# A change to a kernel

A Trainium2 kernel in raw Bass. Each change is traced through the code before it is run; then its result is given, and at the end why.

## The inputs

From the reference program:

~~~python
kernel_name = 'mk_recurrent_d1_jaxref_r4_087aae'
_drawn_inputs = setup_inputs
def setup_inputs(seed: int=0):
    np.random.seed(seed)
    _w = jnp.asarray
    def _L0_attn_setup():
        import jax, jax.numpy as jnp
        import numpy as np
        import math
        EPS_LN = 1e-05
        SCALE = 16.0
        def layer_norm(x, g):
            mean = jnp.mean(x, axis=-1, keepdims=True)
            var = jnp.var(x, axis=-1, keepdims=True)
            return (x - mean) * jax.lax.rsqrt(var + EPS_LN) * g
        def l2norm(t):
            n = jnp.linalg.norm(t, axis=-1, keepdims=True)
            return t / jnp.maximum(n, 1e-12)
        key = jax.random.key(seed)
        ks = jax.random.split(key, 4)
        b, n, dim, h, dh = (4, 512, 256, 8, 64)
        inner = h * dh
        x = jax.random.normal(ks[0], (b, n, dim), dtype=jnp.float32)
        Wq = jax.random.normal(ks[1], (dim, inner), dtype=jnp.float32) * dim ** (-0.5)
        Wkv = jax.random.normal(ks[2], (dim, 2 * dh), dtype=jnp.float32) * dim ** (-0.5)
        Wout = jax.random.normal(ks[3], (inner, dim), dtype=jnp.float32) * inner ** (-0.5)
        norm_g = jnp.ones((dim,), dtype=jnp.float32)
        out_norm_g = jnp.ones((dim,), dtype=jnp.float32)
        return {'x': x, 'norm_g': norm_g, 'Wq': Wq, 'Wkv': Wkv, 'Wout': Wout, 'out_norm_g': out_norm_g}
    _L0_attn_in = _L0_attn_setup()
    def _L0_ffn_setup():
        import jax, jax.numpy as jnp
        import numpy as np
        TOP_K = 2
        CAP_FACTOR = 1.25
        def _gelu(x):
            return 0.5 * x * (1.0 + jnp.tanh(jnp.sqrt(2.0 / jnp.pi) * (x + 0.044715 * x ** 3)))
        key = jax.random.key(seed)
        ks = jax.random.split(key, 6)
        B, S, D, F, E = (4, 512, 256, 1024, 8)
        return {'hidden_states': jax.random.normal(ks[0], (B, S, D), dtype=jnp.float32), 'wr': jax.random.normal(ks[1], (E, D), dtype=jnp.float32) * 0.02, 'w1': jax.random.normal(ks[2], (E, D, F), dtype=jnp.float32) * 0.02, 'b1': jnp.zeros((E, F), dtype=jnp.float32), 'w2': jax.random.normal(ks[3], (E, F, D), dtype=jnp.float32) * 0.02, 'b2': jnp.zeros((E, D), dtype=jnp.float32)}
    _L0_ffn_in = _L0_ffn_setup()
    _d = {'L0_attn_x': _L0_attn_in['x'], 'L0_attn_norm_g': _L0_attn_in['norm_g'], 'L0_attn_Wq': _L0_attn_in['Wq'], 'L0_attn_Wkv': _L0_attn_in['Wkv'], 'L0_attn_Wout': _L0_attn_in['Wout'], 'L0_attn_out_norm_g': _L0_attn_in['out_norm_g'], 'L0_ffn_wr': _L0_ffn_in['wr'], 'L0_ffn_w1': _L0_ffn_in['w1'], 'L0_ffn_b1': _L0_ffn_in['b1'], 'L0_ffn_w2': _L0_ffn_in['w2'], 'L0_ffn_b2': _L0_ffn_in['b2']}
    _x0 = _d['L0_attn_x']
    _d['L0_attn_x'] = jax.random.normal(jax.random.fold_in(jax.random.key(seed), 1), (4, 2048, 256), dtype=_x0.dtype)
    del _x0
    return _d
def setup_inputs(seed=0):
    import zlib
    import numpy as np
    out = dict(_drawn_inputs(seed))
    spreads = {'L0_attn_norm_g': (1.0, 0.583),
     'L0_attn_out_norm_g': (1.0, 0.6),
     'L0_ffn_b1': (0.0, 0.573),
     'L0_ffn_b2': (0.0, 0.1)}
    factors = {}
    for name, (base, spread) in spreads.items():
        noise = np.random.default_rng([zlib.crc32(name.encode()), seed]).standard_normal(out[name].shape)
        drawn = base * np.exp(spread * noise) if base else spread * noise
        out[name] = jnp.asarray(drawn.astype(out[name].dtype))
    for name, factor in factors.items():
        out[name] = (out[name] * factor).astype(out[name].dtype)
    return out
~~~

## The kernel

This version passes the check below. Parts that the changes do not touch are left out, as marked.

~~~python
from contextlib import ExitStack
import numpy as np
import concourse.bass as bass
from concourse import mybir
F32 = mybir.dt.float32
F16 = mybir.dt.float16
BF16 = mybir.dt.bfloat16
I32 = mybir.dt.int32
ALU = mybir.AluOpType
ACT = mybir.ActivationFunctionType
AX = mybir.AxisListType.X
P = 128
GT = 4
# ... lines 14 to 21 left out
class Queue:
    def __init__(self, engine):
        self.engine, self.passed = engine, {}
    def wait_ge(self, sem, value):
        if value > self.passed.get(id(sem), 0):
            self.engine.wait_ge(sem, value)
            self.passed[id(sem)] = value
# ... lines 29 to 31 left out
    def at(self, slot):
        while self.now < slot:
            yield
# ... lines 35 to 39 left out
class Ring:
    def __init__(self, banks):
        self.banks = [(b, None) for b in banks]
    def take(self, sem, value):
        bank, free = self.banks.pop(0)
        self.banks.append((bank, (sem, value)))
        return bank, free
def build_program(nc, x, norm_g, Wq, Wkv, Wout, out_norm_g, wr, w1, b1, w2, b2, out):
    B, S, D = x.shape
    INNER = Wq.shape[1]
    DH = Wkv.shape[1] // 2
    H = INNER // DH
    E, _, F = w1.shape
    T = B * S
    NT = T // P
    GP = GT * P
    NG = NT // GT
    BG = S // GP
    KB = S // P
    DC = D // P
# ... lines 60 to 71 left out
    CUT = (XG + 1) * STEPS + BEHIND
# ... lines 73 to 93 left out
    xn_turned, k_turned, q_turned, o_turned_rows = [
# ... lines 95 to 113 left out
    weighed_in = [[] for _ in slots]
    for at, (kind, a, b) in enumerate(slots):
        if kind == "att":
            place["scores", a] = at
            if b is not None:
                place["weigh", b] = at - b % 2
                weighed_in[at - b % 2].append(b)
        else:
            place[kind, a, b] = at
    def first_step(g):
        return STEPS * g + (BEHIND if g > XG else 0)
    def steps_to(g):
        return first_step(g) + STEPS + BEHIND
# ... lines 127 to 135 stand in the diff
    BY_PE = (XG, NG - 1)
    O_SPLIT, O_TURN, O_PROJECT = [], [], []
    for t in range(NT):
        g, j = divmod(t, GT)
        if g in BY_PE:
            at = experts_at + 4 * j if g == XG else place["post", 0, 0] + 1 + 6 * j
            O_SPLIT.append(at + 1)
# ... lines 143 to 153 stand in the diff
    SCATTER_AT = R_AT + 44
    W_AT = [R_AT + 46, R_AT + 62] + [place["hidden", NQ * (e - 1), 0] + 14 for e in range(2, E)]
    def by_pe(t_id):
        return GT * sum(g < t_id // GT for g in BY_PE) + (t_id % GT if t_id // GT in BY_PE else 0)
    def halves(n):
        late = n >= CUT
        for i in range(2):
            at = n - BEHIND * i - (CUT if late else 0)
            if 0 <= at < (NG - XG - 1 if late else XG + 1) * STEPS:
                g, rest = divmod(at, STEPS)
                yield i, g + (XG + 1 if late else 0), 2 * (rest // KB) + i, rest % KB
    def columns(n):
        active = [i for i, _, _, _ in halves(n)]
        return slice(active[0] * BANK, (active[-1] + 1) * BANK)
    def last_step(hh):
        g, h = divmod(hh, H)
        return first_step(g) + h // 2 * KB + KB - 1 + BEHIND * (h % 2)
    with ExitStack() as ctx:
        def sb(name, shape, dt):
            return ctx.enter_context(nc.sbuf_tensor(name, shape, dt))
        def sem(name):
            return ctx.enter_context(nc.semaphore(name))
# ... lines 176 to 183 left out
        banks = [ctx.enter_context(nc.psum_tensor(f"bank{i}", [P, BANK], F32)) for i in range(4)]
# ... lines 185 to 188 left out
        ident16 = sb("ident16", [P, P], F16)
# ... lines 190 to 212 left out
        s_hl = [sb(f"s_hl{i}", [P, GT, 2, D], F16) for i in range(2)]
# ... lines 214 to 216 left out
        xT_out = sb("xT_out", [P, 2 * DC, GP], F16)
# ... lines 218 to 222 left out
        khl = sb("khl", [P, GT, 2, 2, DH], F16)
# ... lines 224 to 226 left out
        qhl = sb("qhl", [P, H // 2, 2, 2, DH], F16)
        q_his, q_los = qhl[:, :, 0, :, :], qhl[:, :, 1, :, :]
        xT = sb("xT", [P, 2 * DC, S], F16)
        kT = [sb(f"kT{i}", [P, 2, S], F16) for i in range(2)]
        vhl_row = [sb(f"vhl{i}", [P, KB * VW], BF16) for i in range(2)]
        vhl = [v[:, :].rearrange("p (k w) -> p k w", k=KB) for v in vhl_row]
        qT = [sb(f"qT{i}", [P, H, GP], F16) for i in range(2)]
# ... lines 234 to 264 left out
        def xT_of(g):
            return xT[:, :, g * GP:(g + 1) * GP] if g < BG else xT_out[:, :, :]
# ... lines 267 to 275 left out
        m1, m2, best_key, dd, den, _, pk, kk = [vecs[:, i * NT:(i + 1) * NT] for i in range(8)]
        trash = [trash_v[:, k * NT:(k + 1) * NT] for k in range(TOP_K)]
        mask16 = work(w2_hl[1], 4)[3].bitcast(BF16).rearrange("p t e -> p (t e)")[:, 0:NT * E]
        small_loaded, g_loaded, out_g_loaded = sem("small_loaded"), sem("g_loaded"), sem("out_g_loaded")
        pool_const, dve_const = sem("pool_const"), sem("dve_const")
        small_turned, small_copied = sem("small_turned"), sem("small_copied")
        raw_loaded = [sem(f"raw_loaded{i}") for i in range(2)]
        wr_split, wr_left, zero_made = sem("wr_split"), sem("wr_left"), sem("zero_made")
        weights_hi, weights_lo = sem("weights_hi"), sem("weights_lo")
# ... lines 285 to 300 stand in the diff
        o_hi, o_lo, o_turned, oT_copied, oT_loaded, o_projected, o_stat, o_aggr, o_var, o_rstd = [
            sem(n) for n in ("o_hi", "o_lo", "o_turned", "oT_copied", "oT_loaded", "o_projected", "o_stat", "o_aggr",
                             "o_var", "o_rstd")]
        o_stored = [sem(f"o_stored{i}") for i in range(2)]
        s_ready = sem("s_ready")
        s_moved = [sem(f"s_moved{i}") for i in range(3)]
        routed, route_iota, route_exp, route_counted = [sem(n) for n in (
            "routed", "route_iota", "route_exp", "route_counted")]
        rows_zeroed = sem("rows_zeroed")
        rows_loaded, rows_scattered = [[sem(f"{n}{i}") for i in range(4)] for n in ("rows_loaded", "rows_scattered")]
        b2_loaded = [sem(f"b2_loaded{i}") for i in range(2)]
        xgT_loaded = [sem(f"xgT_loaded{i}") for i in range(2)]
        hidden, gelued, h_cast, h_rest = [sem(n) for n in ("hidden", "gelued", "h_cast", "h_rest")]
        expert_out, y_done = sem("expert_out"), sem("y_done")
        y_stored = [sem(f"y_stored{i}") for i in range(2)]
        c_loaded = [sem(f"c_loaded{i}") for i in range(2)]
        y_gathered = [sem(f"y_gathered{i}") for i in range(2)]
        x_again_loaded = [sem(f"x_again_loaded{i}") for i in range(2)]
        out_stored = [sem(f"out_stored{i}") for i in range(2)]
        f_first, f_both, c_tanh, c_silu, c_times, c_added = [sem(n) for n in (
# ... lines 321 to 352 left out
        where = {}
        N_ROUTE = {"prefer": 1, "base_row": 2, "trash0": 3, "trash1": 4, "gap": 16, "mask": 18, "total": 22,
# ... lines 355 to 357 left out
        def _(engine):
            pe, clock = Queue(engine), Clock()
            side = Ring(lent + side_banks)
            def small_transposes():
                bank, _ = side.take(small_copied, 2)
                where["small"] = bank
                pe.wait_ge(small_loaded, 32)
                pe.wait_ge(pool_const, 2)
                for c in range(DC):
                    nc.tensor.transpose(bank[:, c * E:(c + 1) * E], wr_sb[:, c * P:(c + 1) * P], ident32[0:E, 0:E])
                nc.tensor.transpose(bank[:, 64:64 + E * FC], b1_sb[:, :],
                                    ident32[0:E * FC, 0:E * FC]).then_inc(small_turned, 1)
# ... lines 370 to 381 stand in the diff
                        for c in range(DC):
                            at = j * 3 * E
                            t = nc.tensor.matmul(bank[:, at:at + parts * E], X[:, kind * DC + c, j * P:(j + 1) * P],
                                                 wr_parts[:, c, 0:parts, :].rearrange("p k e -> p (k e)"),
                                                 start=(j == 0 and kind == 0 and c == 0),
                                                 stop=(kind == 1 and c == DC - 1), skip_group_check=True)
                t.then_inc(s_scored, 1)
            def route():
                for k, (kind, weights) in enumerate((("total", onesb), ("counted", upto))):
                    yield from clock.at(R_AT + 20 + 3 * k)
                    bank, free = side.take(routed, N_ROUTE[kind])
                    where["route", k] = bank
                    if free:
                        pe.wait_ge(*free)
                    pe.wait_ge(dve_const, 4)
                    pe.wait_ge(routed, N_ROUTE["mask"])
                    nc.tensor.matmul(bank[:, :], weights[:, :], mask16, start=True, stop=True
# ... lines 399 to 405 stand in the diff
                gi = g % BG
                yield from clock.at(KV_AT[g])
                bank, free = side.take(kv_copied, GT * (g + 1))
                where["kv", g] = bank
                if free:
                    pe.wait_ge(*free)
                await_xT(g)
                pe.wait_ge(weights_lo, parts_to[0])
                for j in range(GT):
                    at = gi * GP + j * P
                    n = 0
                    for kind, w in ((0, wkv_hi), (0, wkv_lo), (1, wkv_hi)):
                        for c in range(DC):
                            t = nc.tensor.matmul(bank[:, j * W:(j + 1) * W], xT[:, kind * DC + c, at:at + P],
                                                 w[:, c, :], start=(j == 0 and n == 0), stop=(n == 3 * DC - 1),
# ... lines 421 to 426 stand in the diff
                yield from clock.at(Q_AT[t_id])
                bank, free = side.take(q_squared, t_id + 1)
                where["q", t_id] = bank
                if free:
                    pe.wait_ge(*free)
                await_xT(g)
                pe.wait_ge(weights_lo, parts_to[1])
                n = 0
                for kind, w in ((0, wq_hi), (0, wq_lo), (1, wq_hi)):
                    for c in range(DC):
                        t = nc.tensor.matmul(bank, xT[:, kind * DC + c, at:at + P], w[:, c, :],
# ... lines 438 to 443 stand in the diff
                if g in BY_PE:
                    turned = oT
                    yield from clock.at(O_TURN[t_id])
                    bank, free = side.take(oT_copied, by_pe(t_id) + 1)
                    where["oT", t_id] = bank
                    if free:
                        pe.wait_ge(*free)
                    pe.wait_ge(o_lo, t_id + 1)
                    pe.wait_ge(dve_const, 4)
                    view = bank.bitcast(BF16)
                    for k in range(2):
                        for c in range(IC):
                            cols = slice(c * P, (c + 1) * P)
                            part = o_rest[:, cols] if k else att_top[g % 2][:, j, cols, 1]
                            t = nc.tensor.transpose(view[:, (k * IC + c) * P:(k * IC + c + 1) * P], part,
                                                    identb[:, :])
                    t.then_inc(o_turned, 1)
                yield from clock.at(O_PROJECT[t_id])
                bank, free = side.take(s_ready, t_id + 1)
                where["o", t_id] = bank
                if free:
                    pe.wait_ge(*free)
# ... lines 466 to 471 left out
                for kind, at in ((0, 0), (0, D), (IC, 0)):
                    for c in range(IC):
                        t = nc.tensor.matmul(bank[:, 0:D], turned[:, kind + c, :], wo_hl[:, c, at:at + D],
                                             start=(n == 0), stop=(n == 3 * IC - 1))
# ... lines 476 to 484 stand in the diff
                for k_part, q_part in ((0, 0), (0, 1), (1, 0)):
                    for i, g, h, kb in halves(n):
                        into, keys = pairs[n % 2][:, i * BANK:(i + 1) * BANK], slice(kb * P, (kb + 1) * P)
                        rows = slice(i * DH, (i + 1) * DH)
                        t = nc.tensor.matmul(into, kT[g // BG % 2][rows, k_part, keys],
                                             qT[g % 2][rows, h // 2 * 2 + q_part, :],
                                             start=(k_part + q_part == 0), stop=(k_part == 1))
                t.then_inc(scored, 1)
            def weigh(n, turn):
# ... lines 494 to 501 left out
                for i, g, h, kb in halves(n):
                    b, hh = g // BG, g * H + h
                    V, bank = vhl[b % 2], acc_banks[hh % 3]
                    pe.wait_ge(v_split, BG * b + kb // GT + 1)
# ... lines 506 to 528 left out
            def first_layer(fg, f):
# ... lines 530 to 533 left out
                pe.wait_ge(xgT_loaded[fg % 2], 16 * 2 * DC * (fg // 2 + 1))
# ... lines 535 to 543 left out
            def second_layer(fg, j):
# ... lines 545 to 547 left out
                pe.wait_ge(divided, (XG + 1) * H)
# ... lines 549 to 556 left out
            def main(kind, a, b):
                if kind == "att":
                    if a == 0:
                        for bank, free in side.banks:
                            if free and any(bank is lent_bank for lent_bank in lent):
                                pe.wait_ge(*free)
# ... lines 563 to 579 left out
        def _(engine):
            act, clock = Queue(engine), Clock()
            def cast(o, i):
                return nc.scalar.activation(o, i, ACT.Copy)
            def small_copies():
                bank = where["small"]
                act.wait_ge(small_turned, 1)
                cast(wrT[:, :, :], bank[:, 0:DC * E].rearrange("p (c n) -> p c n", c=DC)).then_inc(small_copied, 1)
                cast(b1T[:, :], bank[:, 64:64 + E * FC]).then_inc(small_copied, 1)
                yield
            def weights(p):
# ... lines 591 to 596 left out
                for (a, b), hi, _, scale in piece_parts(p):
                    if scale is None:
                        cast(hi, shaped(raw[p % 2][:, a:b], hi)).then_inc(weights_hi, 1)
# ... lines 600 to 602 left out
            def statistics(g):
                i = g % 2
                xs = x_of(g)
                yield from clock.at(S_AT[g] + S_NORM[g])
                act.wait_ge(s_shift, g + 1)
                for j in range(GT):
                    if j == 2 and g >= BG:
                        yield
                    nc.scalar.activation(xs[:, j, :], xs[:, j, :], ACT.Identity, scale=rstd[:, g, 0, j:j + 1],
# ... lines 612 to 619 stand in the diff
                nc.scalar.activation(pk, dd, ACT.Exp).then_inc(route_exp, 1)
            def prepare_kv(g):
                yield from clock.at(KV_AT[g])
                act.wait_ge(kv_projected, g + 1)
                act.wait_ge(k_scaled, g)
                act.wait_ge(v_split, g)
                act.wait_ge(s_rstd, g + 1)
# ... lines 627 to 632 stand in the diff
                bank = where["q", t_id]
                act.wait_ge(q_projected, t_id + 1)
                act.wait_ge(q_scaled, t_id)
                act.wait_ge(s_rstd, g + 1)
                nc.scalar.activation(q_f[:, :, :].rearrange("p h n -> p (h n)"), bank, ACT.Copy,
                                     scale=rstd[:, g, 1, j:j + 1]).then_inc(q_copied, 1)
                act.wait_ge(q_lo, t_id)
                nc.scalar.activation(q_n[:, :, :].rearrange("p h n -> p (h n)"), bank, ACT.Square,
# ... lines 641 to 648 stand in the diff
                    yield from clock.at(O_TURN[t_id])
                    act.wait_ge(o_turned, by_pe(t_id) + 1)
                    act.wait_ge(o_projected, t_id)
                    for i in range(2):
                        act.wait_ge(o_stored[i], 16 * ((t_id - by_pe(t_id)) // 2))
                    cast(oT, where["oT", t_id].bitcast(BF16).rearrange(
                        "p (k c) -> p k c", k=2 * IC)).then_inc(oT_copied, 1)
                else:
                    u = t_id - by_pe(t_id)
                    yield from clock.at(O_SPLIT[t_id])
                    act.wait_ge(divided, H * (g + 1))
                    act.wait_ge(o_stored[u % 2], 16 * (u // 2))
                    act.wait_ge(o_projected, GT * (XG + 1) if g > XG else 0)
                    cast(o_hl[u % 2][:, 0, :], att_top[g % 2][:, j, :, 1]).then_inc(o_hi, 1)
# ... lines 663 to 674 left out
            def exponent(n):
                act.wait_ge(scored, n + 1)
# ... lines 677 to 682 left out
            def gelu(fg, f):
# ... lines 684 to 692 left out
                cast(h_hi[fg % 2][:, f, :], h_f32[k % 2]).then_inc(h_cast, 1)
# ... lines 694 to 704 left out
        def _(engine):
            dve, clock = Queue(engine), Clock()
            def constants():
                nc.vector.memset(minus_half[:, :], -0.5).then_inc(dve_const, 1)
                nc.vector.memset(h_f32[0], 0.0).then_inc(zero_made, 1)
                nc.vector.memset(onesb[:, :], 1.0).then_inc(dve_const, 1)
                dve.wait_ge(pool_const, 2)
                nc.vector.tensor_copy(ident16[:, :], ident32[:, :]).then_inc(dve_const, 1)
                nc.vector.tensor_copy(identb[:, :], ident32[:, :]).then_inc(dve_const, 1)
# ... lines 714 to 733 left out
            def statistics(g):
# ... lines 735 to 738 left out
                else:
                    dve.wait_ge(s_loaded, 16 * (g - BG + 1))
# ... lines 741 to 760 left out
                dve.wait_ge(s_normed, GT * g)
# ... lines 762 to 764 left out
                dve.wait_ge(s_hi, g + 1)
                nc.vector.tensor_tensor(s_hl[g % 2][:, :, 1, :], xs[:, :, :], s_hl[g % 2][:, :, 0, :],
                                        ALU.subtract).then_inc(s_lo, 1)
# ... lines 768 to 886 left out
            def prepare_kv(g):
                b, gi = divmod(g, BG)
# ... lines 889 to 892 left out
                dve.wait_ge(k_lo, g)
                nc.vector.tensor_tensor(k_n[:, :, :], k_f, k_f, ALU.mult).then_inc(k_sq, 1)
                if b >= 2:
                    dve.wait_ge(weighed, steps_to(BG * (b - 1) - 1))
# ... lines 897 to 906 left out
                                        ALU.mult, ALU.max).then_inc(k_var, 1)
                yield from clock.at(KV_AT[g] + 5)
                dve.wait_ge(k_rstd, g + 1)
                nc.vector.tensor_tensor(k_n[:, :, :], k_f, k_small[:, 2, :].unsqueeze(2).to_broadcast([P, GT, DH]),
# ... lines 911 to 917 stand in the diff
                                        ALU.subtract).then_inc(k_lo, 1)
            def prepare_q(t_id):
                yield from clock.at(Q_AT[t_id] + 1)
                dve.wait_ge(q_squared, t_id + 1)
                nc.vector.tensor_reduce(q_small[:, 0, :], q_n[:, :, :], AX, ALU.add).then_inc(q_sum, 1)
                dve.wait_ge(q_sum, t_id + 1)
                nc.vector.tensor_scalar(q_small[:, 1, :], q_small[:, 0, :], SCALE ** 2 / (SCALE ** 3),
                                        MIN_NORM ** 2 / SCALE ** 3, ALU.mult, ALU.max).then_inc(q_var, 1)
                yield from clock.at(Q_AT[t_id] + (5 if t_id < GT else 4))
                dve.wait_ge(q_rstd, t_id + 1)
                nc.vector.tensor_tensor(q_n[:, :, :], q_f[:, :, :],
                                        q_small[:, 2, :].unsqueeze(2).to_broadcast([P, H, DH]),
                                        ALU.mult).then_inc(q_scaled, 1)
                yield from clock.at(Q_AT[t_id] + (7 if t_id < GT else 8))
                dve.wait_ge(q_hi, t_id + 1)
                nc.vector.tensor_tensor(q_los, q_n[:, :, :].rearrange("p (a b) n -> p a b n", b=2), q_his,
                                        ALU.subtract).then_inc(q_lo, 1)
            def project_out(t_id):
# ... lines 936 to 938 left out
                dve.wait_ge(divided, H * (g + 1))
# ... lines 940 to 992 left out
            def divide(hh):
# ... lines 994 to 1000 left out
                if h == 0:
                    dve.wait_ge(o_projected, GT * (g - 1))
                    dve.wait_ge(s_hi, BG)
# ... lines 1004 to 1043 left out
        def _(engine):
            pool, clock = Queue(engine), Clock()
            def constants():
                nc.gpsimd.memset(ident32[:, :], 0.0).then_inc(pool_const, 1)
                pool.wait_ge(pool_const, 1)
                nc.gpsimd.affine_select(out=ident32[:, :], in_=ident32[:, :], compare_op=ALU.not_equal, fill=1.0,
                                        base=0, pattern=[[-1, P]], channel_multiplier=1).then_inc(pool_const, 1)
# ... lines 1051 to 1057 left out
            def statistics(g):
                yield from clock.at(S_AT[g] + (3 if g >= BG else 0))
                pool.wait_ge(dve_const, 1)
# ... lines 1061 to 1063 left out
            def route():
                yield from clock.at(R_AT)
                nc.gpsimd.iota(iota_i, [[0, NT], [-1, E]], base=E, channel_multiplier=0).then_inc(route_iota, 1)
                pool.wait_ge(routed, N_ROUTE["prefer"])
                nc.gpsimd.iota(iota_i, [[0, NT], [CAP, E]], base=0, channel_multiplier=0).then_inc(route_iota, 1)
                ii = iota_i.rearrange("p t e -> p (t e)")[:, 0:NT]
                yield
                for k in range(TOP_K):
                    pool.wait_ge(routed, N_ROUTE["trash0"] if k else N_ROUTE["base_row"])
                    nc.gpsimd.iota(ii, [[P, NT]], base=ROWS + k * T, channel_multiplier=1).then_inc(route_iota, 1)
# ... lines 1074 to 1088 left out
            def prepare_q(t_id):
                yield from clock.at(Q_AT[t_id] + 2)
                pool.wait_ge(q_var, t_id + 1)
                power(q_small[:, 2, :], q_small[:, 1, :], H).then_inc(q_rstd, 1)
# ... lines 1093 to 1114 left out
        def _(engine):
            sp, clock = Queue(engine), Clock()
# ... lines 1117 to 1124 left out
            def weights(p):
                yield from clock.at(PIECE_AT[p] - 3)
                if p >= 2:
                    sp.wait_ge(weights_lo, parts_to[p - 2])
# ... lines 1129 to 1131 left out
            def bias(e):
                yield from clock.at(max(W_AT[e], place["weigh", CUT - 1] + 1))
                sp.wait_ge(weighed, CUT)
                sp.wait_ge(y_done, GT * NQ * (e - 1))
                nc.sync.dma_start(b2_rows[e % 2], b2[e].partition_broadcast(P)).then_inc(b2_loaded[e % 2], 16)
            def statistics(g):
                if 0 < g < BG:
                    yield from clock.at((0, 0, 1, 2)[g])
                    nc.sync.dma_start(early_x[g], x_groups[g]).then_inc(early_loaded[g], 16)
                elif g >= BG:
                    yield from clock.at(S_AT[g] - 4)
                    if g > BG:
                        sp.wait_ge(s_lo, g)
                    nc.sync.dma_start(x_of(g)[:, :, :], x_groups[g]).then_inc(s_loaded, 16)
                yield from clock.at(S_AT[g] + S_STORE[g])
                sp.wait_ge(s_lo, g + 1)
# ... lines 1148 to 1176 stand in the diff
                    nc.sync.dma_start(kT[b % 2][:, k, gi * GP:(gi + 1) * GP], k_turned[g, :, k * P:(k + 1) * P],
# ... lines 1178 to 1195 stand in the diff
                nc.sync.dma_start(zeroed_rows[i], h_f32[0].bitcast(F16)).then_inc(rows_zeroed, 16)
            def move_rows(t):
                i = t % 4
                yield from clock.at(SCATTER_AT + 2 * t - 6)
                for k in range(2):
                    sp.wait_ge(s_stored[k], 16 * NG // 2)
                sp.wait_ge(s_scored, NG)
                sp.wait_ge(rows_scattered[i], 16 * TOP_K * (t // 4))
                nc.sync.dma_start(moving[i], xn_tiles[t]).then_inc(rows_loaded[i], 16)
            def load_routed(fg):
                yield from clock.at(max(SCATTER_AT + 2 * NT, O_PROJECT[XG * GT - 1]) + 8 if fg < 2 else
                                    place["hidden", fg - 2, FC - 1])
                for i in range(4):
                    sp.wait_ge(rows_scattered[i], 16 * TOP_K * NT // 4)
                sp.wait_ge(o_projected, XG * GT)
                sp.wait_ge(hidden, FC * (fg - 1))
# ... lines 1212 to 1214 left out
            def project_out(t_id):
                g, j = divmod(t_id, GT)
                if g not in BY_PE:
                    u = t_id - by_pe(t_id)
                    yield from clock.at(O_SPLIT[t_id] + 2)
                    sp.wait_ge(o_hi, u + 1)
                    sp.wait_ge(o_lo, t_id + 1)
                    nc.sync.dma_start(o_tiles[t_id], o_hl[u % 2][:, :, :].rearrange("p k n -> p (k n)")
                                      ).then_inc(o_stored[u % 2], 16)
                    if j == GT - 1:
                        yield from clock.at(O_TURN[t_id])
                        for i in range(2):
                            sp.wait_ge(o_stored[i], 16 * (u + 1) // 2)
# ... lines 1228 to 1231 left out
                if t_id < EARLY:
                    sp.wait_ge(s_ready, t_id + 1)
                    nc.sync.dma_start(attn_tiles[t_id], s_rows[t_id % 3][:, :]).then_inc(s_moved[t_id % 3], 16)
            def store_rows(fg):
                yield from clock.at(place["second", fg, GT - 1] + 1)
                sp.wait_ge(y_done, GT * (fg + 1))
                nc.sync.dma_start(expert_groups[fg], yout[fg % 2]
                                  ).then_inc(y_stored[fg % 2], 16)
            def combine(t_id):
                i = C_SEQ[t_id]
                yield from clock.at(C_AT[t_id])
                sp.wait_ge(expert_out, FG * GT)
                if t_id < EARLY:
                    sp.wait_ge(s_moved[t_id % 3], 16 * (t_id // 3 + 1))
                    if t_id >= 2:
                        sp.wait_ge(c_times, C_SEQ[t_id - 2] + 1)
                    nc.sync.dma_start(c_rows[t_id % 2], attn_tiles[t_id]).then_inc(c_loaded[t_id % 2], 16)
                sp.wait_ge(c_added, i - 1)
                nc.sync.dma_start(x_again[i % 2], x_tiles[t_id]).then_inc(x_again_loaded[i % 2], 16)
                yield from clock.at(C_AT[t_id] + 16)
                sp.wait_ge(c_added, i + 1)
# ... lines 1253 to 1260 left out
            for i in range(2):
                sp.wait_ge(out_stored[i], 16 * NT // 2)
_INS = ["L0_attn_x", "L0_attn_norm_g", "L0_attn_Wq", "L0_attn_Wkv", "L0_attn_Wout", "L0_attn_out_norm_g",
        "L0_ffn_wr", "L0_ffn_w1", "L0_ffn_b1", "L0_ffn_w2", "L0_ffn_b2"]
def kernel(**inputs):
# ... lines 1266 to 1269 left out
    for name in _INS:
        a = np.ascontiguousarray(inputs[name])
        arrays[f"in_{name}"] = a
        args.append(nc.dram_tensor(f"in_{name}", a.shape, mybir.dt.from_np(a.dtype), kind="ExternalInput").ap())
    shape = arrays["in_L0_attn_x"].shape
    args.append(nc.dram_tensor("out_0", shape, F32, kind="ExternalOutput").ap())
# ... lines 1276 to 1278 left out
~~~

## The check

Each version is built for the chip and then run in the instruction-level simulator with its race detector on. The run must end, and the outputs must be finite and agree with the reference within bounds. A version can fail by a data race, a semaphore race, a deadlock, NaN or inf, wrong values, a read of memory that it has not written, or a refusal by the build. The simulator fills memory that was never written with NaN and refuses most reads of bytes that still belong to an earlier tile.

## Change 1, to the kernel above

~~~diff
--- before.py
+++ after.py
@@ -127,9 +127,10 @@
     base = [place["scores", first_step(g)] for g in range(NG)]
     S_AT = [3 * g for g in range(BG)] + [base[0] + 24 * (g - BG) - 1 for g in range(BG, NG)]
     S_SHIFT, S_NORM, S_HI, S_LO, S_STORE, S_TURN, S_LOGITS = [
-        [early] * BG + [late] * (NG - BG) for early, late in ((3, 5), (4, 7), (5, 9), (6, 11), (7, 12), (9, 15), (12, 26))]
+        [early] * BG + [late] * (NG - BG) for early, late in ((3, 5), (4, 7), (5, 9), (6, 11), (9, 12), (9, 15), (12, 26))]
     KV_AT = [12 + 6 * g for g in range(BG)]
     KV_AT += [base[g - BG] + 38 for g in range(BG, NG)]
+    EARLY_K_TURN, EARLY_Q_TURN = 9, 11
     Q_AT = [12 + 6 * j for j in range(GT)]
     for t in range(GT, NT):
         Q_AT.append(max(base[0] + 1, base[t // GT - 1] + 16 * (t % GT) - 2))
@@ -143,11 +144,11 @@
             O_TURN.append(at + 4)
             O_PROJECT.append(at + 7)
         else:
-            O_SPLIT.append(base[g + 1] + 12 + 4 * j)
-            O_TURN.append(base[g + 1] + 30)
-            O_PROJECT.append(base[g + 1] + 35 + 8 * j)
+            O_SPLIT.append(base[g + 1] + 11 + 3 * j)
+            O_TURN.append(base[g + 1] + 24)
+            O_PROJECT.append(base[g + 1] + 36 + 8 * j)
     C_AT = [base[XG + 1] + 20 + 13 * t if t < EARLY else O_SPLIT[t] + 8 if t // GT in BY_PE else
-            base[t // GT + 1] + 33 + 12 * (t % GT) for t in range(NT)]
+            base[t // GT + 1] + 34 + 12 * (t % GT) for t in range(NT)]
     C_ORDER = sorted(range(NT), key=lambda t: C_AT[t])
     C_SEQ = {t: i for i, t in enumerate(C_ORDER)}
     R_AT = S_AT[-1] + S_LOGITS[-1] + 2
@@ -285,16 +286,19 @@
         s_loaded, s_stat, s_aggr, s_var, s_inv, s_var2, s_rstd, s_shift = [sem(n) for n in (
             "s_loaded", "s_stat", "s_aggr", "s_var", "s_inv", "s_var2", "s_rstd", "s_shift")]
         early_loaded = [sem(f"early_loaded{g}") for g in range(BG)]
-        s_normed, s_hi, s_lo, x_turned, s_scored, s_logits = [sem(n) for n in (
-            "s_normed", "s_hi", "s_lo", "x_turned", "s_scored", "s_logits")]
+        s_normed, s_hi, s_lo, s_turned, s_turned_copied, x_turned, s_scored, s_logits = [sem(n) for n in (
+            "s_normed", "s_hi", "s_lo", "s_turned", "s_turned_copied", "x_turned", "s_scored", "s_logits")]
         s_stored = [sem(f"s_stored{i}") for i in range(2)]
         xT_loaded, kv_projected, kv_copied = [sem(n) for n in ("xT_loaded", "kv_projected", "kv_copied")]
+        k_turned_early, kT_copied, q_turned_early, qT_copied = [
+            sem(n) for n in ("k_turned_early", "kT_copied", "q_turned_early", "qT_copied")]
         v_hi, v_split, k_sq, k_sum, k_var, k_rstd, k_scaled, k_hi, k_lo, k_stored, kT_loaded = [
             sem(n) for n in ("v_hi", "v_split", "k_sq", "k_sum", "k_var", "k_rstd", "k_scaled", "k_hi", "k_lo",
                              "k_stored", "kT_loaded")]
-        q_projected, q_copied, q_squared, q_sum, q_var, q_rstd, q_scaled, q_hi, q_lo, q_stored, qT_loaded = [
+        q_projected, q_copied, q_squared, q_sum, q_var, q_rstd, q_scaled, q_hi, q_lo, q_stored = [
             sem(n) for n in ("q_projected", "q_copied", "q_squared", "q_sum", "q_var", "q_rstd", "q_scaled",
-                             "q_hi", "q_lo", "q_stored", "qT_loaded")]
+                             "q_hi", "q_lo", "q_stored")]
+        qT_loaded = [sem(f"qT_loaded{i}") for i in range(H // 2)]
         scored, exped, lowed, half_weighed, weighed = [sem(n) for n in (
             "scored", "exped", "lowed", "half_weighed", "weighed")]
         head_inv, divided = sem("head_inv"), sem("divided")
@@ -370,12 +374,33 @@
                 yield
             def statistics(g):
                 X = xT_of(g)
+                for half in range(2 if g < BG else 0):
+                    yield from clock.at(S_AT[g] + S_TURN[g] + half)
+                    bank, free = side.take(s_turned_copied, 2 * g + half + 1)
+                    where["xT", g, half] = bank
+                    if free:
+                        pe.wait_ge(*free)
+                    pe.wait_ge(s_lo, g + 1)
+                    pe.wait_ge(dve_const, 4)
+                    view = bank.bitcast(F16)
+                    n = 0
+                    for k in range(2):
+                        for c in range(DC):
+                            for j in range(2):
+                                t = nc.tensor.transpose(view[:, n * P:(n + 1) * P],
+                                                        s_hl[g % 2][:, 2 * half + j, k, c * P:(c + 1) * P],
+                                                        ident16[:, :])
+                                n += 1
+                    t.then_inc(s_turned, 1)
                 yield from clock.at(S_AT[g] + S_LOGITS[g])
                 bank, free = side.take(s_logits, g + 1)
                 where["logits", g] = bank
                 if free:
                     pe.wait_ge(*free)
-                pe.wait_ge(x_turned, 16 * 2 * DC * (g + 1))
+                if g < BG:
+                    pe.wait_ge(s_turned_copied, 2 * (g + 1))
+                else:
+                    pe.wait_ge(x_turned, 16 * 2 * DC * (g - BG + 1))
                 pe.wait_ge(wr_split, 3)
                 for j in range(GT):
                     for kind, parts in ((0, 3), (1, 2)):
@@ -399,7 +424,7 @@
                                      ).then_inc(route_counted, 1)
             def await_xT(g):
                 if g < BG:
-                    pe.wait_ge(x_turned, 16 * 2 * DC * (g + 1))
+                    pe.wait_ge(s_turned_copied, 2 * (g + 1))
                 else:
                     pe.wait_ge(xT_loaded, 16 * 2 * DC * (g - BG + 1))
             def prepare_kv(g):
@@ -421,6 +446,19 @@
                                                  skip_group_check=True)
                             n += 1
                 t.then_inc(kv_projected, 1)
+                if g < BG:
+                    yield from clock.at(KV_AT[g] + EARLY_K_TURN)
+                    bank, free = side.take(kT_copied, g + 1)
+                    where["kT", g] = bank
+                    if free:
+                        pe.wait_ge(*free)
+                    pe.wait_ge(k_lo, g + 1)
+                    view = bank.bitcast(F16)
+                    for k in range(2):
+                        for j in range(GT):
+                            t = nc.tensor.transpose(view[:, (k * GT + j) * P:(k * GT + j + 1) * P],
+                                                    khl[:, j, k, :, :].rearrange("p a b -> p (a b)"), ident16[:, :])
+                    t.then_inc(k_turned_early, 1)
             def prepare_q(t_id):
                 g, j = divmod(t_id, GT)
                 at = (g % BG) * GP + j * P
@@ -438,6 +476,19 @@
                                              start=(n == 0), stop=(n == 3 * DC - 1))
                         n += 1
                 t.then_inc(q_projected, 1)
+                if t_id < GT:
+                    yield from clock.at(Q_AT[t_id] + EARLY_Q_TURN)
+                    bank, free = side.take(qT_copied, t_id + 1)
+                    where["qT", t_id] = bank
+                    if free:
+                        pe.wait_ge(*free)
+                    pe.wait_ge(q_lo, t_id + 1)
+                    view = bank.bitcast(F16)
+                    for h in range(H):
+                        t = nc.tensor.transpose(view[:, h * P:(h + 1) * P],
+                                                qhl[:, h // 2, h % 2, :, :].rearrange("p a b -> p (a b)"),
+                                                ident16[:, :])
+                    t.then_inc(q_turned_early, 1)
             def project_out(t_id):
                 g, j = divmod(t_id, GT)
                 turned = oT_group[g % 2][:, :, j * P:(j + 1) * P]
@@ -476,9 +527,15 @@
                         n += 1
                 t.then_inc(o_projected, 1)
             def scores(n):
-                for _, g, _, kb in halves(n):
-                    pe.wait_ge(qT_loaded, 16 * H * (g + 1))
-                    pe.wait_ge(kT_loaded, 16 * 2 * (BG * (g // BG) + kb // GT + 1))
+                for _, g, h, kb in halves(n):
+                    if g == 0:
+                        pe.wait_ge(qT_copied, GT)
+                    else:
+                        pe.wait_ge(qT_loaded[h // 2], 16 * 2 * g)
+                    if g < BG:
+                        pe.wait_ge(kT_copied, kb // GT + 1)
+                    else:
+                        pe.wait_ge(kT_loaded, 16 * 2 * (BG * (g // BG - 1) + kb // GT + 1))
                 if n == CUT:
                     pe.wait_ge(gelued, FG * FC)
                 pe.wait_ge(exped, n - 1)
@@ -612,8 +669,15 @@
                                          bias=shift[:, j:j + 1]).then_inc(s_normed, 1)
                 yield from clock.at(S_AT[g] + S_HI[g])
                 act.wait_ge(s_normed, GT * (g + 1))
+                act.wait_ge(s_turned, 2 * min(g - 1, BG))
                 act.wait_ge(s_stored[i], 16 * (g // 2))
                 cast(s_hl[i][:, :, 0, :], x_of(g)[:, :, :]).then_inc(s_hi, 1)
+                for half in range(2 if g < BG else 0):
+                    yield from clock.at(S_AT[g] + S_TURN[g] + half)
+                    act.wait_ge(s_turned, 2 * g + half + 1)
+                    cast(xT_of(g)[:, :, half * 2 * P:(half + 1) * 2 * P],
+                         where["xT", g, half].bitcast(F16).rearrange("p (k c) -> p k c", k=2 * DC)
+                         ).then_inc(s_turned_copied, 1)
             def route():
                 yield from clock.at(R_AT + 13)
                 act.wait_ge(routed, N_ROUTE["gap"])
@@ -627,6 +691,11 @@
                 for j in range(GT):
                     nc.scalar.activation(kv_f[:, j, :], where["kv", g][:, j * W:(j + 1) * W], ACT.Copy,
                                          scale=rstd[:, g, 1, j:j + 1]).then_inc(kv_copied, 1)
+                if g < BG:
+                    yield from clock.at(KV_AT[g] + EARLY_K_TURN)
+                    act.wait_ge(k_turned_early, g + 1)
+                    cast(kT[0][:, :, g * GP:(g + 1) * GP], where["kT", g].bitcast(F16).rearrange(
+                        "p (k c) -> p k c", k=2)).then_inc(kT_copied, 1)
             def prepare_q(t_id):
                 g, j = divmod(t_id, GT)
                 yield from clock.at(Q_AT[t_id])
@@ -641,8 +710,14 @@
                                      scale=rstd[:, g, 1, j:j + 1]).then_inc(q_squared, 1)
                 yield from clock.at(Q_AT[t_id] + 6)
                 act.wait_ge(q_scaled, t_id + 1)
-                act.wait_ge(q_stored, 16 * t_id)
+                act.wait_ge(q_turned_early, min(t_id, GT))
+                act.wait_ge(q_stored, 16 * (t_id - GT) if t_id > GT else 0)
                 cast(q_his, q_n[:, :, :].rearrange("p (a b) n -> p a b n", b=2)).then_inc(q_hi, 1)
+                if t_id < GT:
+                    yield from clock.at(Q_AT[t_id] + EARLY_Q_TURN)
+                    act.wait_ge(q_turned_early, t_id + 1)
+                    cast(qT[0][:, :, j * P:(j + 1) * P], where["qT", t_id].bitcast(F16).rearrange(
+                        "p (h c) -> p h c", h=H)).then_inc(qT_copied, 1)
             def project_out(t_id):
                 g, j = divmod(t_id, GT)
                 if g in BY_PE:
@@ -911,7 +986,8 @@
                                         ALU.mult).then_inc(k_scaled, 1)
                 twice = k_n[:, :, :].unsqueeze(2).to_broadcast([P, GT, 2, DH])
                 dve.wait_ge(k_scaled, g + 1)
-                dve.wait_ge(k_stored, 16 * g)
+                dve.wait_ge(k_turned_early, min(g, BG))
+                dve.wait_ge(k_stored, 16 * (g - BG) if g > BG else 0)
                 nc.vector.tensor_copy(khl[:, :, 0, :, :], twice).then_inc(k_hi, 1)
                 dve.wait_ge(k_hi, g + 1)
                 nc.vector.tensor_tensor(khl[:, :, 1, :, :], twice, khl[:, :, 0, :, :],
@@ -1148,29 +1224,32 @@
                 nc.sync.dma_start(xn_groups[g], s_hl[g % 2][:, :, :, :].rearrange("p j k d -> p j (k d)")
                                   ).then_inc(s_stored[g % 2], 16)
                 yield from clock.at(S_AT[g] + S_TURN[g])
+                if g < BG:
+                    return
                 sp.wait_ge(s_stored[g % 2], 16 * (g // 2 + 1))
                 if g > BG:
                     sp.wait_ge(s_scored, g)
                 for k in range(2 * DC):
-                    nc.sync.dma_start(xT_of(g)[:, k, :], xn_turned[g, :, k * P:(k + 1) * P],
+                    nc.sync.dma_start(xT_out[:, k, :], xn_turned[g, :, k * P:(k + 1) * P],
                                       transpose=True).then_inc(x_turned, 16)
             def prepare_kv(g):
                 b, gi = divmod(g, BG)
-                if g >= BG:
-                    yield from clock.at(KV_AT[g] - 14)
-                    sp.wait_ge(s_stored[g % 2], 16 * (g // 2 + 1))
-                    sp.wait_ge(q_projected, GT * (g - BG + 1))
-                    sp.wait_ge(kv_projected, g)
-                    sp.wait_ge(s_scored, BG)
-                    for k in range(2 * DC):
-                        nc.sync.dma_start(xT[:, k, gi * GP:(gi + 1) * GP], xn_turned[g, :, k * P:(k + 1) * P],
-                                          transpose=True).then_inc(xT_loaded, 16)
+                if g < BG:
+                    return
+                yield from clock.at(KV_AT[g] - 22)
+                sp.wait_ge(s_stored[g % 2], 16 * (g // 2 + 1))
+                sp.wait_ge(q_projected, GT * (g - BG + 1))
+                sp.wait_ge(kv_projected, g)
+                sp.wait_ge(s_scored, BG)
+                for k in range(2 * DC):
+                    nc.sync.dma_start(xT[:, k, gi * GP:(gi + 1) * GP], xn_turned[g, :, k * P:(k + 1) * P],
+                                      transpose=True).then_inc(xT_loaded, 16)
                 yield from clock.at(KV_AT[g] + 7)
                 sp.wait_ge(k_lo, g + 1)
                 nc.sync.dma_start(k_groups[g], khl[:, :, :, :, :].rearrange("p j k a b -> p j (k a b)")
                                   ).then_inc(k_stored, 16)
                 yield from clock.at(KV_AT[g] + 10)
-                sp.wait_ge(k_stored, 16 * (g + 1))
+                sp.wait_ge(k_stored, 16 * (g - BG + 1))
                 if b >= 2:
                     sp.wait_ge(scored, steps_to(BG * (b - 1) - 1))
                 for k in range(2):
@@ -1178,18 +1257,21 @@
                                       transpose=True).then_inc(kT_loaded, 16)
             def prepare_q(t_id):
                 g, j = divmod(t_id, GT)
+                if g == 0:
+                    return
                 yield from clock.at(Q_AT[t_id] + 9)
                 sp.wait_ge(q_lo, t_id + 1)
                 nc.sync.dma_start(q_tiles[t_id], qhl[:, :, :, :, :].rearrange("p a k b n -> p (a k b n)")
                                   ).then_inc(q_stored, 16)
                 if j == GT - 1:
                     yield from clock.at(Q_AT[t_id] + 12)
-                    sp.wait_ge(q_stored, 16 * GT * (g + 1))
+                    sp.wait_ge(q_stored, 16 * GT * g)
                     if g >= 2:
                         sp.wait_ge(scored, steps_to(g - 2))
+                    sp.wait_ge(scored, first_step(g - 1) + (H // 2 - 1) * KB + 1)
                     for k in range(H):
                         nc.sync.dma_start(qT[g % 2][:, k, :], q_turned[g, :, k * P:(k + 1) * P],
-                                          transpose=True).then_inc(qT_loaded, 16)
+                                          transpose=True).then_inc(qT_loaded[k // 2], 16)
             def zero_rows(i):
                 yield from clock.at(base[0] + 3 * i)
                 sp.wait_ge(zero_made, 1)
~~~

### Trace

1. Hunks in order.
   - Schedule: early `S_STORE` 7→9; `EARLY_K_TURN, EARLY_Q_TURN = 9, 11`; `O_SPLIT`, `O_TURN`, `O_PROJECT` and `C_AT` move.
   - Semaphores: adds `s_turned`, `s_turned_copied`, `k_turned_early`, `kT_copied`, `q_turned_early`, `qT_copied`; `qT_loaded` becomes four.
   - PE: early transposes of `s_hl`, `khl` and `qhl` into side banks; new waits in logits, `await_xT` and `scores`.
   - ACT: copies from those banks into `xT`, `kT[0]`, `qT[0]`; guards on `s_hl` and `qhl`.
   - DVE: guard on `khl`.
   - SP: early k and q stores and early transposing loads go; counts shift; the xT load moves from `KV_AT - 14` to `- 22`; a `scored` wait is added.

2. Sizes: S=2048, D=256, so BG=4, KB=16, DC=2, H=8, NG=16, NT=64, GP=512. `S_AT` is 0, 3, 6, 9; the early `KV_AT` and `Q_AT` are 12, 18, 24, 30.

3. Does the x transpose fit, and is its layout right? `n` runs 0..7, giving 1024 F16 columns, 2048 bytes, one bank. The order k, c, j places chunk k*DC+c at column 256*(k*DC+c), with j at 0 or 128. ACT reads `"p (k c)"` with k=4 and c=256 into columns half*256 onward. Logits read `kind * DC + c` at `j * P`, which matches. Source and `ident16` are both F16. The Trainium skill's PSUM page says a 2-byte transpose writes aligned pairs correctly at unit step and even runs, which these are.

4. Are its sources ready and protected? PE waits `s_lo >= g+1`, and `dve_const >= 4` covers `ident16`. Reuse of `s_hl`: `act.wait_ge(s_turned, 2 * min(g - 1, BG))` gives no wait for g=0 and 1, 2 for g=2 (group 0 turned), 4 for g=3, 6 for g=4 (group 2, same buffer), and 8 for g=5 (group 3). The store guard `s_stored[i]` remains, so the transposes and the store of the old contents are both covered.

5. Can these waits cycle? For g=3, ACT `s_hi` at slot 14 needs `s_turned` 4, issued by PE at slots 12 and 13. PE's q(0) at slot 12 waits on weights; ACT already waited at slot 12 for `q_projected` 1 before the change, so no weight cast it needs could sit behind that. ACT copies of group 1 stand at 12 and 13, and logits(3) at slot 21 needs copies issued by slot 19. The order runs forward.

6. K transposes: eight 128-column pieces at `(k * GT + j) * P` fill 1024 columns. ACT splits k=2, c=512 into `kT[0][:, :, g*512:]`. The old DRAM row was `(k a b)` and chunk k was turned, so the contents agree. PE waits `k_lo >= g+1`. Next writer: `k_turned_early >= min(g, BG)`; g=1 waits 1, g=4 waits 4, and g=5 also waits `k_stored >= 16`, the store of group 4. All reads of `khl` are covered.

7. Q transposes: piece h reads `qhl[:, h // 2, h % 2]`; the old row order was a, k, b, n, so chunk h is the same. The copy splits 8 by 128 into `qT[0]` columns j*128. `scores` reads `h // 2 * 2 + q_part`, matching. Rewrite guard: t=1 waits 1, t=4 waits 4, t=5 waits `q_stored >= 16`, t=63 waits 16*59. SP then waits `16 * GT * g`: 64 for g=1, 960 for g=15, exactly the tiles stored.

8. Within the early q chain: tile 0's q_lo is at DVE slot 19, PE turns at 23, ACT copies at 23, ACT writes q_hi(1) at 24. The same six-slot spacing leads to 41 for tile 3. No tile's rewrite precedes its turn in any queue.

9. Side banks: each new take names the ACT copy that ends the tenancy, and `free` is awaited before the transpose. `main` at a==0 waits the `free` of lent banks. The copies wait for a `t.then_inc` on the last transpose; the skill's TensorE page says matmuls complete in program order, so that one increment covers the group.

10. Could `scores(0)` precede the turn at slot 41 on PE? It waits `qT_copied >= 4`, so that would hang if `base[0]` were at or below 41. The lines that build `slots` are left out. The printed lines do not decide it; the former q load stood at slot 42 on SP, which hints that the lead-in is long enough.

11. Can `qT_loaded` be met by another group's increments? Each semaphore gets two DMAs of 16 per group, and `scores` waits 32*g. For g=2, SP first waits `scored >= first_step(1) + 49`. Step first_step(1)+48 has rest//KB = 3 and waited `qT_loaded[3] >= 32`; pairs 0 to 2 were awaited at steps +0, +16, +32. Group 1's increments are therefore all observed before group 2 issues. The same holds after CUT, since `first_step(XG+1)` equals CUT. Closed.

12. Does that wait hang SP? It stands at slot base[g-1]+58. The experts sit between attention steps CUT-1 and CUT, as `n == CUT` waits all gelus and `bias` waits `weighed` CUT. Within a group the steps look consecutive, putting the awaited step near base[g-1]+48, behind nothing SP issues later.

13. qT and kT reuse: group 2 into `qT[0]` waits `scored >= steps_to(0)`, and those scores waited for the ACT copies. Batch 2 into `kT[0]` waits scores through group 3. `kT_loaded` for b=1 begins at 32 with kb//GT=0, matching the dropped four groups.

14. `x_turned`: g=4 waits 64, g=15 waits 768; SP issues four loads per group from g=4. The earlier xT load for g=4 is at base[0]+16, after its store at base[0]+11; it waits `s_stored` for that store, and `q_projected` 4, `kv_projected` 4 and `s_scored` 4, which are all readers of the old columns. For g=5, q_projected 8 comes from base[0]+46, before base[0]+80.

15. O schedule: stores at O_SPLIT+2 reach base+22, before O_TURN at base+24. Buffer u+2 is cast at +17, after its store was issued at +13. C_AT and O_PROJECT both move by one. DVE waits `divided` in `project_out`, while `divide` also runs on DVE; whether `divide` of the last head is issued before the earlier split depends on lines left out.

16. Forecast: counts, layouts and reuse guards agree. The riskiest new access is the shared-count read of `qT`, closed by the added `scored` wait. Remaining doubt lies in unseen slot placement: the turn at 41 and the split at base+11, either of which would show as a hang. The printed lines support a pass.

Verdict before the run: it passes the check (chance of passing: 75 in 100).

### Result

The version passed the check. It also gave the right result on a Trainium2 chip.

## Why change 1 passed

A near version failed with a semaphore race:

~~~text
SemaphoreRace: PE (I-3853) waits for semaphore $164 qT_loaded >= 32, which can be met by SP (I-82056) (incremented it to 16), SP (I-82057) (incremented it to 32) and also by SP (I-82061) (incremented it to 96), SP (I-82062) (incremented it to 112): on hardware the wait may pass after either.
~~~

From that version to this one:

~~~diff
--- before.py
+++ after.py
@@ -296,7 +296,8 @@
             sem(n) for n in ("v_hi", "v_split", "k_sq", "k_sum", "k_var", "k_rstd", "k_scaled", "k_hi", "k_lo",
                              "k_stored", "kT_loaded")]
-        q_projected, q_copied, q_squared, q_sum, q_var, q_rstd, q_scaled, q_hi, q_lo, q_stored, qT_loaded = [
+        q_projected, q_copied, q_squared, q_sum, q_var, q_rstd, q_scaled, q_hi, q_lo, q_stored = [
             sem(n) for n in ("q_projected", "q_copied", "q_squared", "q_sum", "q_var", "q_rstd", "q_scaled",
-                             "q_hi", "q_lo", "q_stored", "qT_loaded")]
+                             "q_hi", "q_lo", "q_stored")]
+        qT_loaded = [sem(f"qT_loaded{i}") for i in range(H // 2)]
         scored, exped, lowed, half_weighed, weighed = [sem(n) for n in (
             "scored", "exped", "lowed", "half_weighed", "weighed")]
@@ -531,5 +532,5 @@
                         pe.wait_ge(qT_copied, GT)
                     else:
-                        pe.wait_ge(qT_loaded, 16 * (H * (g - 1) + 2 * (h // 2 + 1)))
+                        pe.wait_ge(qT_loaded[h // 2], 16 * 2 * g)
                     if g < BG:
                         pe.wait_ge(kT_copied, kb // GT + 1)
@@ -1268,7 +1269,8 @@
                     if g >= 2:
                         sp.wait_ge(scored, steps_to(g - 2))
+                    sp.wait_ge(scored, first_step(g - 1) + (H // 2 - 1) * KB + 1)
                     for k in range(H):
                         nc.sync.dma_start(qT[g % 2][:, k, :], q_turned[g, :, k * P:(k + 1) * P],
-                                          transpose=True).then_inc(qT_loaded, 16)
+                                          transpose=True).then_inc(qT_loaded[k // 2], 16)
             def zero_rows(i):
                 yield from clock.at(base[0] + 3 * i)
~~~

The place most easily broken is the split of the q loads over semaphores. `scores` for g ≥ 1 wants only one head pair's two parts, so it waits for part of a group's eight transposing loads. With one counter that wait was `16 * (H * (g - 1) + 2 * (h // 2 + 1))`: for g=1, h // 2 = 0 it is 32. All eight loads raise the same `qT_loaded` and nothing orders their completions, so 32 can come from loads other than the pair's. The message says this: I-82056 and I-82057 can meet the wait, and so can I-82061 and I-82062.

Here `qT_loaded[k // 2]` gets exactly two increments of 16 per group and the wait is `16 * 2 * g`, the full total through group g. Both loads of the pair must have landed.

Across groups, `sp.wait_ge(scored, first_step(g - 1) + (H // 2 - 1) * KB + 1)` holds group g's loads until group g-1's first step of pair 3 is scored. For g ≥ 2, PE has by then passed all four `qT_loaded` waits for group g-1; group 0 waits on `qT_copied` instead. The rule comes from the message; the Trainium skill's DMA page agrees that DMAs finish independently and that a shared count can fill early. The near run shows the single counter's failure; the added `scored` wait alone was not run.

The trace in hindsight. The forecast was right. Step 11 decided it: two increments of 16 per semaphore and group, 32*g awaited, and the `scored` guard between groups. For g=2 the guard is first_step(1) + 49, recounted as (4 - 1) * 16 + 1 = 49. It did not spell out the hazard within one group, that a prefix of eight loads on one counter proves nothing about which landed; its count of two loads per semaphore covers it.



Steps 10 and 15 rested on left-out lines, the building of `slots` and the DVE `divide` order; step 12 read the consecutive attention steps as likely. The pass settles all three doubts: no hang from the q turn at slot 41, from SP's `scored` wait, or from the earlier `O_SPLIT`.

To carry over. When a wait is narrowed from all of several DMAs to some of them, check that the awaited DMAs alone raise that semaphore up to the awaited value, and that the next round's DMAs are held until the earlier waits have passed or the increments they count have landed.
